# A change to a kernel

A Trainium2 kernel in Tile for eight cores. Each change is traced through the code before it is run; then its result is given, and at the end why.

## The inputs

From the reference program:

~~~python
kernel_name = 'mk_perceiver_d1_seqx_r2_e166c1'
~~~

The reference program's inputs, by name, type and shape, before any split over the cores:

~~~text
x: bfloat16 [4, 128, 512]
ctx_1024: bfloat16 [4, 2048, 512]
L0_xattn_Wq: bfloat16 [512, 512]
L0_xattn_bq: bfloat16 [512]
L0_xattn_Wk: bfloat16 [512, 512]
L0_xattn_bk: bfloat16 [512]
L0_xattn_Wv: bfloat16 [512, 512]
L0_xattn_bv: bfloat16 [512]
L0_xattn_Wo: bfloat16 [512, 512]
L0_xattn_bo: bfloat16 [512]
L0_attn_w_qkv: bfloat16 [1536, 512]
L0_attn_b_qkv: bfloat16 [1536]
L0_ffn_Wr: bfloat16 [512, 8]
L0_ffn_br: bfloat16 [8]
L0_ffn_W1: bfloat16 [8, 512, 1024]
L0_ffn_b1: bfloat16 [8, 1024]
L0_ffn_W2: bfloat16 [8, 1024, 512]
L0_ffn_b2: bfloat16 [8, 512]
~~~

## The kernel

This version passes the check below.

~~~python
import contextlib
import concourse.bass as bass
from concourse import mybir
from concourse.masks import make_identity
from concourse.kernels.custom_comms.operand import get_peer_info
from concourse.libnrt import PhysicalAddress
from concourse.replica_groups import get_hbm_peer, logical_to_physical_core_id
BF = mybir.dt.bfloat16
FH = mybir.dt.float16
F32 = mybir.dt.float32
I32 = mybir.dt.int32
ALU = mybir.AluOpType
ACTF = mybir.ActivationFunctionType
AX = mybir.AxisListType
ET = mybir.EngineType
EPS = 1e-5
ISQ = 1.0 / (32.0 ** 0.5)
ALL8 = ("core_a", "core_b", "hbm")
G8 = [list(range(8))]
ZHI, ZLO = 1e30, 1e-30
def input_shard_spec():
    return {
        "x": (("core_a", "core_b"), None, None),
        "ctx_1024": (("core_a", "core_b"), "hbm", None),
        "L0_ffn_W1": (ALL8, None, None),
        "L0_ffn_W2": (ALL8, None, None),
        "L0_ffn_b1": (ALL8, None),
    }
def kernel(tc, ins, outs):
    nc = tc.nc
    out = outs[0]
    x, ctx = ins["x"], ins["ctx_1024"]
    with contextlib.ExitStack() as es:
        sb = es.enter_context(tc.sbuf_pool(name="sb", bufs=1))
        wk = es.enter_context(tc.sbuf_pool(name="wk", bufs=3))
        ps = es.enter_context(tc.psum_pool(name="ps", bufs=1))
        def T(shape, dt, name):
            return sb.tile(shape, dt, name=name)
        def W(shape, dt):
            return ps.tile(shape, dt, name="w", tag="w", bufs=3)
        def B(tag, shape, dt):
            return ps.tile(shape, dt, name=tag, tag=tag)
        pid_s = nc.sync.partition_id()
        pid_v = nc.vector.partition_id()
        pid_a = nc.scalar.partition_id()
        wz = T([128, 512], BF, "wz")
        nc.vector.memset(wz[:], 0.0)
        onesq = T([128, 128], BF, "onesq")
        nc.vector.memset(onesq[:], 1.0)
        idb = T([128, 128], BF, "idb")
        make_identity(nc, idb[:])
        mhalf = T([128, 1], F32, "mhalf")
        nc.gpsimd.memset(mhalf[:], -0.5)
        iot = T([64, 8], F32, "iot")
        nc.gpsimd.iota(iot[:], pattern=[[1, 8]], base=0, channel_multiplier=0, allow_small_or_imprecise_dtypes=True)
        idh = T([128, 128], FH, "idh")
        nc.gpsimd.tensor_copy(idh[:], idb[:])
        idf = T([128, 128], F32, "idf")
        nc.gpsimd.tensor_copy(idf[:], idb[:])
        brow = T([128, 3, 512], BF, "brow")
        nc.gpsimd.memset(brow[:], 0.0)
        oE = T([128, 3, 512], BF, "oE")
        nc.gpsimd.memset(oE[:], 0.0)
        oL = T([16, 8, 512], BF, "oL")
        pre = T([128, 1], BF, "pre")
        nc.scalar.activation(pre[:], wz[:, 0:1], ACTF.Exp)
        def warm(n, w=512):
            pw = W([128, 512], F32)
            for _ in range(n):
                nc.tensor.matmul(pw[:, 0:w], wz[:, 0:128], wz[:, 0:w], start=True, stop=True)
        x_sb = T([128, 512], BF, "x_sb")
        cx = T([128, 8, 512], BF, "cx")
        wq = T([128, 4, 512], BF, "wq")
        wkk = T([128, 4, 512], BF, "wkk")
        wv = T([128, 4, 512], BF, "wv")
        wo = T([128, 4, 512], BF, "wo")
        wqn = T([128, 12, 512], BF, "wqn")
        xo = T([128, 512], BF, "xo")
        w1 = T([128, 4, 1024], BF, "w1")
        w2 = T([128, 8, 512], BF, "w2")
        wr = T([128, 4, 8], BF, "wr")
        rows = T([1, 3080], BF, "rows")
        bvb = T([128, 512], BF, "bvb")
        b2a = T([128, 512], BF, "b2a")
        nc.gpsimd.memset(b2a[:], 0.0)
        brb = T([64, 8], BF, "brb")
        GT = T([128, 64], BF, "GT")
        nc.gpsimd.memset(GT[:], 0.0)
        def kpn(w):
            return w.rearrange("(k p) n -> p k n", p=128)
        def ctl(eng, a, b):
            eng.dma_start(out=cx[:, a:b, :], in_=ctx[0, 128 * a:128 * b, :].rearrange("(t p) d -> p t d", p=128))
        nrow = {}
        def ldrow(eng, nm, src, o):
            eng.dma_start(out=rows[:, o:o + src.shape[-1]], in_=src)
            nrow[nm] = o
        ctl(nc.sync, 0, 2)
        nc.sync.dma_start(out=x_sb[:], in_=x[0])
        nc.sync.dma_start(out=wkk[:], in_=kpn(ins["L0_xattn_Wk"]))
        ldrow(nc.sync, "bk", ins["L0_xattn_bk"][:].unsqueeze(0), 0)
        nc.sync.dma_start(out=wq[:], in_=kpn(ins["L0_xattn_Wq"]))
        ctl(nc.sync, 2, 4)
        ldrow(nc.sync, "bq", ins["L0_xattn_bq"][:].unsqueeze(0), 512)
        nc.sync.dma_start(out=wv[:], in_=kpn(ins["L0_xattn_Wv"]))
        nc.sync.dma_start(out=bvb[:], in_=ins["L0_xattn_bv"][:].unsqueeze(0).broadcast_to([128, 512]))
        ctl(nc.sync, 4, 6)
        ctl(nc.sync, 6, 8)
        nc.sync.dma_start(out=wqn[:], in_=ins["L0_attn_w_qkv"].rearrange("(o p) d -> p o d", p=128))
        nc.sync.dma_start(out=wo[:], in_=kpn(ins["L0_xattn_Wo"]))
        jj = pid_s % 2
        nc.sync.dma_start(out=xo[0:64, :], in_=x[0, bass.ds(jj * 64, 64), :])
        nc.sync.dma_start(out=xo[64:128, :], in_=x[0].rearrange("(h j q) d -> j q h d", h=16, j=2)[bass.ds(jj, 1)])
        nc.sync.dma_start(out=brow[0:1, 0, :], in_=ins["L0_xattn_bo"][:].unsqueeze(0))
        nc.sync.dma_start(out=brow[0:1, 2, :], in_=ins["L0_xattn_bv"][:].unsqueeze(0))
        nc.sync.dma_start(out=brow[0:1, 1, :], in_=ins["L0_attn_b_qkv"][1024:1536].unsqueeze(0))
        nc.sync.dma_start(out=b2a[0:8, :], in_=ins["L0_ffn_b2"][:, :])
        ldrow(nc.sync, "bqk", ins["L0_attn_b_qkv"][0:1024].unsqueeze(0), 1024)
        ldrow(nc.sync, "b1", ins["L0_ffn_b1"][:], 2048)
        nc.sync.dma_start(out=brb[:], in_=ins["L0_ffn_br"][:].unsqueeze(0).broadcast_to([64, 8]))
        nc.sync.dma_start(out=w1[:], in_=kpn(ins["L0_ffn_W1"][0]))
        nc.sync.dma_start(out=w2[:], in_=kpn(ins["L0_ffn_W2"][0]))
        nc.sync.dma_start(out=wr[:], in_=kpn(ins["L0_ffn_Wr"]))
        def row(nm, a, n):
            o = nrow[nm]
            return rows[:, o + a:o + a + n]
        def cols(nm, n, name):
            t = T([128, n], F32, name)
            pb = W([128, n], F32)
            for c in range(n):
                nc.tensor.matmul(pb[:, c:c + 1], row(nm, 128 * c, 128), onesq[0:1, 0:1], start=True, stop=True)
            nc.scalar.copy(t[:], pb[:])
            return t
        def ln(srcs, n, dst, o=0, mid=None):
            w = 512 // len(srcs)
            st = wk.tile([128, 2, 6], F32, name="st")[o:o + n]
            mv = wk.tile([128, 2], F32, name="mv")[o:o + n]
            rs = wk.tile([128, 1], F32, name="rs")[o:o + n]
            ve = wk.tile([128, 1], F32, name="ve")[o:o + n]
            for i, src in enumerate(srcs):
                nc.vector.bn_stats(st[:, i, :], src)
            nc.vector.bn_aggr(mv, st[:, 0:len(srcs), :])
            nc.vector.tensor_scalar(ve, mv[:, 1:2], EPS, None, op0=ALU.add)
            nc.gpsimd.tensor_tensor(rs, ve, mhalf[o:o + n, :], op=ALU.pow)
            if mid:
                mid()
            if len(srcs) == 2:
                nm = wk.tile([128, 1], F32, name="nm")[o:o + n]
                nc.vector.scalar_tensor_tensor(nm, mv[:, 0:1], -1.0, rs, op0=ALU.mult, op1=ALU.mult)
                nc.scalar.activation(dst[1], srcs[1], ACTF.Identity, scale=rs, bias=nm)
            nc.vector.tensor_scalar(dst[0], srcs[0], mv[:, 0:1], rs, op0=ALU.subtract, op1=ALU.mult)
            return mv[:, 0:1], rs
        xn = T([128, 512], FH, "xn")
        xnT = T([128, 4, 128], FH, "xnT")
        qT = T([128, 4, 128], FH, "qT")
        cT = T([128, 4, 1024], BF, "cT")
        kT = T([128, 4, 1024], BF, "kT")
        Z = T([128, 7, 4, 4], F32, "Z")
        Z7 = T([128, 18], F32, "Z7")
        pv = B("pv", [128, 4, 128], F32)
        wT = T([128, 4, 1536], BF, "wT")
        def trans(i):
            p = W([128, 4, 128], BF)
            for k in range(4):
                nc.tensor.transpose(p[:, k, :], cx[:, i, k * 128:(k + 1) * 128], idb[:])
            (nc.scalar.copy if i == 0 else nc.vector.tensor_copy)(cT[:, :, i * 128:(i + 1) * 128], p[:])
        def wtrans(o, eng=None, tag=None):
            p = B(tag, [128, 4, 128], BF) if tag else W([128, 4, 128], BF)
            for k in range(4):
                nc.tensor.transpose(p[:, k, :], wqn[:, o, k * 128:(k + 1) * 128], idb[:])
            (nc.vector.tensor_copy if eng else nc.scalar.copy)(wT[:, :, o * 128:(o + 1) * 128], p[:])
        def kproj(t0, n, c, dve=False):
            p = W([128, n * 128], F32)
            sl = slice(t0 * 128, (t0 + n) * 128)
            for k in range(4):
                nc.tensor.matmul(p[:], wkk[:, k, c * 128:(c + 1) * 128], cT[:, k, sl], start=(k == 0), stop=(k == 3))
            if dve:
                nc.vector.tensor_scalar(kT[:, c, sl], p[:], bkc[:, c:c + 1], None, op0=ALU.add)
            else:
                nc.scalar.activation(kT[:, c, sl], p[:], ACTF.Identity, bias=bkc[:, c:c + 1])
        def scores(kt, exact=False):
            scs = [B(f"sc{r}", [128, 4, 128], F32) if r > 1 or not exact else W([128, 4, 128], F32) for r in range(4)]
            for c, r in [(c, 2 * h + r) for h in range(2) for c in range(4) for r in range(2)]:
                    nc.tensor.matmul(scs[r][:, c, :], kt[32 * r:32 * r + 32, c, :], qT[32 * r:32 * r + 32, c, :], start=True, stop=True)
            return scs
        def vproj(ct, bias=False):
            p = W([128, 512], F32)
            if bias:
                nc.tensor.matmul(p[:], onesq[:], brow[:, 2, :], start=True, stop=False)
            for k in range(4):
                nc.tensor.matmul(p[:], ct[:, k, :], wv[:, k, :], start=(k == 0 and not bias), stop=(k == 3))
            return p
        def add1(E, t1, a, b):
            nc.vector.tensor_tensor(t1[:, a:b], E[:, a:b, :, 0:64], E[:, a:b, :, 64:128], op=ALU.add)
        def add2(t1, t2, eng=nc.vector):
            eng.tensor_tensor(t2[:], t1[:, :, :, 0:32], t1[:, :, :, 32:64], op=ALU.add)
        def zred(t2, z):
            nc.vector.tensor_reduce(z, t2[:], axis=AX.X, op=ALU.add)
        def vbias(p):
            vb = wk.tile([128, 512], BF, name="vb", bufs=4)
            nc.vector.tensor_tensor(vb[:], p[:], bvb[:], op=ALU.add)
            return vb
        def vscale(vb, z, last=False):
            rz = wk.tile([128, 4, 4], F32, name="rz")
            nc.vector.reciprocal(rz[:], z)
            vs = wk.tile([128, 4, 4, 32], BF, name="vs", bufs=4)
            eng = nc.vector if last else nc.gpsimd
            eng.tensor_tensor(vs[:], vb[:].rearrange("p (c r d) -> p c r d", c=4, r=4), rz[:].rearrange("p r c -> p c r").unsqueeze(3).broadcast_to([128, 4, 4, 32]), op=ALU.mult)
            return vs
        def pvm(E, vs, first, last):
            for c in range(4):
                for r in range(4):
                    nc.tensor.matmul(pv[32 * r:32 * r + 32, c, :], vs[:, c, r, :], E[:, r, c, :], start=(first and c == 0), stop=last, tile_position=(0, 32 * r), skip_group_check=True)
        aS = T([128, 4, 128], FH, "aS")
        aO = T([128, 4, 128], FH, "aO")
        aR = T([128, 4, 128], FH, "aR")
        def evac(dst, ja, jv):
            pvr = pv[:].rearrange("p c (h j q) -> p c h j q", j=2, q=4)
            nc.scalar.copy(dst[:, :, 0:64], pv[:, :, bass.ds(ja * 64, 64)])
            nc.vector.tensor_copy(dst[:, :, 64:128].rearrange("p c (q h) -> p c h q", q=4), pvr[:, :, :, bass.ds(jv, 1), :].rearrange("p c h j q -> p c h (j q)"))
        PEQ = {ET.PE, ET.DVE, ET.Activation}
        with tc.manual_schedule(engines=PEQ):
            warm(9)
            trans(0)
            def mid():
                trans(1)
            bkc = cols("bk", 4, "bkc")
            ln([x_sb[:]], 128, [xn[:]], mid=mid)
            for c in range(4):
                kproj(0, 2, c)
            pt = W([128, 4, 128], FH)
            for k in range(4):
                nc.tensor.transpose(pt[:, k, :], xn[:, k * 128:(k + 1) * 128], idh[:])
            nc.vector.tensor_copy(xnT[:], pt[:])
            trans(2)
            trans(3)
            bqc = cols("bq", 4, "bqc")
            pq = W([128, 4, 128], F32)
            for c in range(4):
                for k in range(4):
                    nc.tensor.matmul(pq[:, c, :], wq[:, k, c * 128:(c + 1) * 128], xnT[:, k, :], start=(k == 0), stop=(k == 3))
            nc.vector.tensor_tensor(qT[:], pq[:], bqc[:].unsqueeze(2).broadcast_to([128, 4, 128]), op=ALU.add)
            kproj(2, 2, 0)
            kproj(2, 2, 1)
            VA = 5
            Es, t2s, ps_, vbs, vss = {}, {}, {}, {}, {}
            def zof(i):
                return Z[:, i] if i < 7 else Z7[:, 1:17].rearrange("p (a b) -> p a b", a=4)
            def sc(i):
                E = Es[i] = wk.tile([128, 4, 4, 128], BF, name="E", bufs=6)
                scs = scores(kT[:, :, i * 128:(i + 1) * 128])
                for r in range(4):
                    nc.scalar.activation(E[:, r], scs[r][:], ACTF.Exp, scale=ISQ)
            def vp(i):
                ps_[i] = vproj(cT[:, :, i * 128:(i + 1) * 128], bias=(i >= VA))
                if i >= VA:
                    vbs[i] = wk.tile([128, 512], BF, name="vb", bufs=4)
                    nc.scalar.copy(vbs[i][:], ps_[i][:])
            def dv(i):
                t1 = wk.tile([128, 4, 4, 64], BF, name="t1")
                t2 = t2s[i] = wk.tile([128, 4, 4, 32], BF, name="t2")
                if i < 7:
                    add1(Es[i], t1, 0, 4)
                else:
                    add1(Es[i], t1, 0, 2)
                if i:
                    zred(t2s[i - 1], zof(i - 1))
                if i == 7:
                    add1(Es[i], t1, 2, 4)
                    nc.vector.tensor_reduce(Z7[:, 0:1], Z[:].rearrange("p a b c -> p (a b c)"), axis=AX.X, op=ALU.min)
                add2(t1, t2, nc.vector if i == 7 else nc.gpsimd)
                if i:
                    vss[i - 1] = vscale(vbs[i - 1], zof(i - 1))
                if i < VA:
                    vbs[i] = vbias(ps_[i])
            def PV(i):
                pvm(Es[i], vss[i], first=(i == 0), last=(i == 7))
            sc(0)
            kproj(2, 2, 2, True)
            kproj(2, 2, 3, True)
            trans(4)
            trans(5)
            sc(1)
            trans(6)
            trans(7)
            vp(0)
            dv(0)
            kproj(4, 4, 0)
            sc(2)
            kproj(4, 4, 1)
            vp(1)
            dv(1)
            sc(3)
            pj = T([64, 3], F32, "pj")
            nc.vector.tensor_copy(pj[:, 0:1], iot[:, bass.ds(pid_v, 1)])
            nc.vector.tensor_copy(pj[:, 1:2], iot[:, bass.ds(pid_v % 2, 1)])
            nc.vector.tensor_copy(pj[:, 2:3], iot[:, bass.ds((pid_v + 1) % 2, 1)])
            kproj(4, 4, 2)
            kproj(4, 4, 3)
            vp(2)
            dv(2)
            sc(4)
            pja = T([64, 2], F32, "pja")
            nc.scalar.copy(pja[:, 0:1], iot[:, bass.ds(pid_a % 2, 1)])
            nc.scalar.copy(pja[:, 1:2], iot[:, bass.ds((pid_a + 1) % 2, 1)])
            PV(0)
            vp(3)
            dv(3)
            sc(5)
            PV(1)
            vp(4)
            dv(4)
            sc(6)
            PV(2)
            vp(5)
            dv(5)
            sc(7)
            PV(3)
            vp(6)
            dv(6)
            PV(4)
            vp(7)
            dv(7)
            PV(5)
            for o, tag in ((0, "sc2"), (1, "sc3"), (2, None)):
                wtrans(o, 0, tag)
            nc.vector.tensor_reduce(Z7[:, 17:18], Z[:].rearrange("p a b c -> p (a b c)"), axis=AX.X, op=ALU.max)
            zred(t2s[7], zof(7))
            PV(6)
            wtrans(3)
            vss[7] = vscale(vbs[7], zof(7), last=True)
            zz = T([128, 2], F32, "zz")
            nc.vector.tensor_reduce(zz[:, 0:1], Z7[:, 1:18], axis=AX.X, op=ALU.max)
            nc.vector.tensor_reduce(zz[:, 1:2], Z7[:, 0:17], axis=AX.X, op=ALU.min)
            zb = T([128, 1], F32, "zb")
            nc.vector.tensor_scalar(zb[:], zz[:, 0:1], ZHI, None, op0=ALU.is_gt)
            bad = T([128, 1], BF, "bad")
            nc.vector.scalar_tensor_tensor(bad[:], zz[:, 1:2], ZLO, zb[:], op0=ALU.is_lt, op1=ALU.add)
            PV(7)
            pf = W([1, 1], F32)
            nc.tensor.matmul(pf[:], bad[:], onesq[:, 0:1], start=True, stop=True)
            fl = T([1, 1], I32, "fl")
            nc.vector.tensor_scalar(fl[:], pf[:], 0.5, None, op0=ALU.is_gt)
            evac(aS, (pid_a + 1) % 2, (pid_v + 1) % 2)
            X1a = B("sc0", [128, 256], F32)
            X1b = B("sc1", [128, 256], F32)
            for X, n0 in ((X1a, 0), (X1b, 256)):
                nc.tensor.matmul(X[:], idb[:], xo[:, n0:n0 + 256], start=True, stop=False, skip_group_check=True)
                nc.tensor.matmul(X[:], onesq[:], brow[:, 0, n0:n0 + 256], start=False, stop=False, skip_group_check=True)
            warm(3)
        wrf = T([128, 4, 8], F32, "wrf")
        nc.gpsimd.tensor_copy(wrf[:], wr[:])
        sel = T([128, 4, 4, 16], BF, "sel")
        nc.gpsimd.memset(sel[:], 0.0)
        flv = nc.values_load(fl[0:1, 0:1], engines=(ET.PE, ET.DVE, ET.Activation, ET.Pool, ET.SP), min_val=0, max_val=1)
        with tc.If(flv != 0):
            nc.tensor.matmul(pv[:].rearrange("p a b -> p (a b)"), wz[:, 0:128], wz[:], start=True, stop=False, skip_group_check=True)
            with tc.For_i(0, 8) as i:
                kS = wk.tile([128, 4, 128], BF, name="kS", bufs=1)
                cS = wk.tile([128, 4, 128], BF, name="cS", bufs=1)
                nc.vector.tensor_copy(kS[:], kT[:, :, bass.ds(i * 128, 128)])
                nc.vector.tensor_copy(cS[:], cT[:, :, bass.ds(i * 128, 128)])
                scs = scores(kS, exact=True)
                E = wk.tile([128, 4, 4, 128], BF, name="E", bufs=6)
                for r in range(4):
                    m = wk.tile([128, 4], F32, name="smax")
                    d = wk.tile([128, 4, 128], F32, name="sdif", bufs=1)
                    nc.vector.tensor_reduce(m[:], scs[r][:], axis=AX.X, op=ALU.max)
                    nc.vector.tensor_tensor(d[:], scs[r][:], m[:].unsqueeze(2).broadcast_to([128, 4, 128]), op=ALU.subtract)
                    nc.scalar.activation(E[:, r], d[:], ACTF.Exp, scale=ISQ)
                p = vproj(cS)
                zx = wk.tile([128, 4, 4], F32, name="zx")
                t1 = wk.tile([128, 4, 4, 64], BF, name="t1")
                t2 = wk.tile([128, 4, 4, 32], BF, name="t2")
                add1(E, t1, 0, 4)
                add2(t1, t2)
                zred(t2, zx[:])
                pvm(E, vscale(vbias(p), zx[:]), False, False)
            evac(aS, (pid_a + 1) % 2, (pid_v + 1) % 2)
            evac(aO, pid_a % 2, pid_v % 2)
        with tc.collective(replica_groups=G8, shared_outs=[aR[:]], sems=1, alternate_barrier_sems=True) as cc:
            (sem,) = cc.sems
            for arm in tc.SwitchCoreId([ET.Pool], n=128):
                peer = get_hbm_peer(arm.pa)
                cc.remote_dma(aR[:], aS[:], remote_sem=sem, pid=peer.peer_pid, routing_id=peer.peer_routing_id, dma_engine_mask=peer.peer_dma_mask)
            cc.wait_inc(sem, 16, acquire=[aR[:]])
        with tc.manual_schedule(engines={ET.PE, ET.DVE, ET.Activation}):
            evac(aO, pid_a % 2, pid_v % 2)
            bqkc = cols("bqk", 8, "bqkc")
            wtrans(4, 1, "sc2")
            wtrans(5, 1, "sc3")
            for src, X, n0 in [(aO, X1a, 0), (aO, X1b, 256), (aR, X1a, 0), (aR, X1b, 256)]:
                for c in range(4):
                    nc.tensor.matmul(X[:], src[:, c, :], wo[:, c, n0:n0 + 256], start=False, stop=(src is aR and c == 3), skip_group_check=True)
            def mid():
                for o, eng, tag in ((6, 0, "sc2"), (9, 1, "sc3"), (7, 0, None), (10, 1, None)):
                    wtrans(o, eng, tag)
            h1a = T([64, 256], BF, "h1a")
            h1b = T([64, 256], BF, "h1b")
            ln([X1a[0:64, :], X1b[0:64, :]], 64, [h1a[:], h1b[:]], mid=mid)
            warm(2)
            hT = T([128, 4, 64], BF, "hT")
            p = W([128, 4, 64], BF)
            for k in range(4):
                nc.tensor.transpose(p[:, k, :], (h1a, h1b)[k // 2][:, (k % 2) * 128:(k % 2) * 128 + 128], idb[0:64, 0:64])
            nc.vector.tensor_copy(hT[:], p[:])
            wtrans(8, 0, "sc2")
            wtrans(11, 0, "sc3")
            qk2 = [T([128, 2, 2, 64], BF, f"qk2{hf}") for hf in range(2)]
            for hf in range(2):
                p = W([128, 2, 2, 64], F32)
                for qk in range(2):
                    for c2 in range(2):
                        o = 4 * qk + 2 * hf + c2
                        for k in range(4):
                            nc.tensor.matmul(p[:, qk, c2, :], wT[:, k, o * 128:(o + 1) * 128], hT[:, k, :], start=(k == 0), stop=(k == 3))
                nc.vector.tensor_tensor(qk2[hf][:], p[:], bqkc[:].rearrange("p (q f c) -> p f q c", q=2, f=2)[:, hf].unsqueeze(3).broadcast_to([128, 2, 2, 64]), op=ALU.add)
            Ps, sums, exps = [], [], []
            for r in range(4):
                sc2 = W([128, 2, 64], F32) if r == 1 else B(("pv", "", "sc2", "sc3")[r], [128, 2, 64], F32)
                for c in range(4):
                    half = c % 2
                    nc.tensor.matmul(sc2[64 * half:64 * half + 64, c // 2, :], qk2[c // 2][32 * r:32 * r + 32, 0, c % 2, :], qk2[c // 2][32 * r:32 * r + 32, 1, c % 2, :], start=True, stop=True, tile_position=(32 * r, 64 * half), skip_group_check=True)
                m2 = wk.tile([128, 2], F32, name="m2", bufs=4)
                P = wk.tile([128, 2, 64], BF, name="P", bufs=4)
                rs2 = wk.tile([128, 2], F32, name="rs2", bufs=4)
                nc.vector.tensor_reduce(m2[:], sc2[:], axis=AX.X, op=ALU.max)
                if r < 2:
                    nm2 = wk.tile([128, 2], F32, name="nm2", bufs=4)
                    nc.vector.tensor_scalar(nm2[:], m2[:], -ISQ, None, op0=ALU.mult)
                    for c2 in range(2):
                        nc.scalar.activation(P[:, c2, :], sc2[:, c2, :], ACTF.Exp, scale=ISQ, bias=nm2[:, c2:c2 + 1], accum_out=rs2[:, c2:c2 + 1])
                else:
                    dd = wk.tile([128, 2, 64], F32, name="dd")
                    nc.vector.tensor_tensor(dd[:], sc2[:], m2[:].unsqueeze(2).broadcast_to([128, 2, 64]), op=ALU.subtract)
                    nc.scalar.activation(P[:], dd[:], ACTF.Exp, scale=ISQ)
                Ps.append((P, rs2))
            va = T([64, 512], BF, "va")
            pw = W([64, 512], F32)
            for k in range(4):
                nc.tensor.matmul(pw[:], hT[:, k, :], wT[:, k, 1024:1536], start=(k == 0), stop=False)
            nc.tensor.matmul(pw[:], onesq[:, 0:64], brow[:, 1, :], start=False, stop=True)
            warm(2)
            nc.scalar.copy(va[:], pw[:])
            PTs, Pns = [], []
            for r in range(4):
                P, rs2 = Ps[r]
                if r >= 2:
                    nc.vector.tensor_reduce(rs2[:], P[:], axis=AX.X, op=ALU.add)
                rr2 = wk.tile([128, 2], F32, name="rr2", bufs=4)
                nc.vector.reciprocal(rr2[:], rs2[:])
                Pn = wk.tile([128, 2, 64], BF, name="Pn", bufs=4)
                (nc.gpsimd if r < 2 else nc.vector).tensor_tensor(Pn[:], P[:], rr2[:].unsqueeze(2).broadcast_to([128, 2, 64]), op=ALU.mult)
                Pns.append(Pn)
            for hf in range(2):
                pp = W([64, 4, 128], BF)
                for r2 in range(2):
                    for c2 in range(2):
                        nc.tensor.transpose(pp[:, r2 * 2 + c2, :], Pns[2 * hf + r2][:, c2, :], idb[:])
                    if hf and not r2:
                        warm(1)
                PT = T([64, 4, 128], BF, f"PT{hf}")
                (nc.scalar.copy if hf == 0 else nc.vector.tensor_copy)(PT[:], pp[:])
                PTs.append(PT)
            oC = T([32, 16, 4, 4, 4], BF, "oC")
            for r0, r1, eng in ((0, 2, nc.scalar.copy), (2, 3, nc.scalar.copy), (3, 4, nc.vector.tensor_copy)):
                p = W([32, 16, 4, 4, r1 - r0], F32)
                for r in range(r0, r1):
                    for c in range(4):
                        h = 4 * c + r
                        nc.tensor.matmul(p[:, :, :, c, r - r0].rearrange("d u q -> d q u"), va[:, 32 * h:32 * h + 32], PTs[r // 2][:, (r % 2) * 2 + c // 2, 64 * (c % 2):64 * (c % 2) + 64], start=True, stop=True, skip_group_check=True)
                if r0 == 0:
                    warm(1)
                eng(oC[:, :, :, :, r0:r1].rearrange("d u q c r -> d (u q c) r"), p[:].rearrange("d u q c r -> d (u q c) r"))
            warm(2)
            for u in range(16):
                nc.tensor.matmul((X1a, X1b)[u // 8][64:128, 32 * (u % 8):32 * (u % 8) + 32], oC[:, u].rearrange("d q c r -> d (q c r)"), idb[0:32, 0:32], start=False, stop=True, tile_position=(0, 64), skip_group_check=True)
            warm(7)
            t16 = [T([128, 256], BF, f"t16{i}") for i in range(2)]
            mu2, rs_2 = ln([X1a[64:128, :], X1b[64:128, :]], 64, [t16[0][64:128, :], t16[1][64:128, :]], 64)
            p = W([128, 4, 64], BF)
            for k in range(4):
                nc.tensor.transpose(p[:, k, :], t16[k // 2][64:128, (k % 2) * 128:(k % 2) * 128 + 128], idb[64:128, 64:128])
            tT = [T([128, 4, 32], BF, f"tT{h}") for h in range(2)]
            for h in range(2):
                nc.vector.tensor_copy(tT[h][:], p[:, :, 32 * h:32 * h + 32])
            t32 = T([128, 512], F32, "t32")
            for X, n0 in ((X1a, 0), (X1b, 256)):
                nc.vector.tensor_scalar(t32[64:128, n0:n0 + 256], X[64:128, :], mu2, rs_2, op0=ALU.subtract, op1=ALU.mult)
            b1f = cols("b1", 8, "b1f")
            warm(3)
            p = W([128, 4, 64], F32)
            for k in range(4):
                nc.tensor.transpose(p[:, k, :], t32[64:128, k * 128:(k + 1) * 128], idf[64:128, 64:128])
            tTf = T([128, 4, 64], F32, "tTf")
            nc.vector.tensor_copy(tTf[:], p[:])
            du = T([64, 16], F32, "du")
            dt4 = T([64, 4], F32, "dt4")
            m16 = T([128, 16], F32, "m16")
            nc.vector.tensor_reduce(du[:], idf[0:64, 0:64].rearrange("p (t u) -> p u t", u=16), axis=AX.X, op=ALU.add)
            nc.vector.tensor_reduce(dt4[:], idf[0:64, 0:64].rearrange("p (t u) -> p t u", u=16), axis=AX.X, op=ALU.add)
            nc.vector.tensor_reduce(m16[:], idf[:].rearrange("p (r u) -> p u r", u=16), axis=AX.X, op=ALU.add)
        tA = [T([128, 8, 128], BF, f"tA{h}") for h in range(2)]
        lg = T([64, 8], F32, "lg")
        mx = T([64, 8], F32, "mx")
        ix = T([64, 8], mybir.dt.uint32, "ix")
        ixf = T([64, 1], F32, "ixf")
        ex = T([64, 8], F32, "ex")
        se = T([64, 1], F32, "se")
        Gt = T([64, 8], F32, "Gt")
        GA = T([64, 8, 8], F32, "GA")
        hm = T([128, 8, 512], BF, "hm")
        ftags = ["pv", "sc2", "sc3"]
        def hpart(n):
            h, m = divmod(n, 8)
            p = B(ftags[n % 3], [128, 256], F32)
            for k in range(4):
                rhs = tA[h][:].rearrange("p R (k t u) -> p k t R u", k=4, t=2)[:, k]
                nc.tensor.matmul(p[:], w1[:, k, m * 128:(m + 1) * 128], rhs, start=(k == 0), stop=(k == 3))
            dst = hm[:, m, 256 * h:256 * h + 256]
            if n % 2 == 0:
                nc.scalar.activation(dst, p[:], ACTF.Relu, bias=b1f[:, m:m + 1])
            else:
                nc.vector.tensor_scalar(dst, p[:], b1f[:, m:m + 1], 0.0, op0=ALU.add, op1=ALU.max)
        mq = tc.manual_schedule(engines={ET.PE})
        mq.__enter__()
        with tc.collective(replica_groups=G8, shared_outs=[tA[0][:], tA[1][:], GA[:]], sems=3) as cc:
            incs = [cc.remote_dma_broadcast_einops(tA[h][:], tT[h][:].rearrange("p k t -> p (k t)"), remote_sem=cc.sems[h], repeat="R p f -> S p R f") for h in range(2)]
            cc.wait_inc(cc.sems[0], incs[0], acquire=[tA[0][:]])
            hpart(0)
            p = W([64, 8], F32)
            for k in range(4):
                nc.tensor.matmul(p[:], tTf[:, k, :], wrf[:, k, :], start=(k == 0), stop=(k == 3))
            nc.vector.tensor_tensor(lg[:], p[:], brb[:], op=ALU.add)
            nc.vector.max(mx[:], lg[:])
            nc.vector.max_index(ix[:], mx[:], lg[:])
            nc.vector.tensor_copy(ixf[:], ix[:, 0:1])
            nc.vector.tensor_scalar(ex[:], lg[:], mx[:, 0:1], None, op0=ALU.subtract)
            nc.scalar.activation(ex[:], ex[:], ACTF.Exp)
            nc.vector.tensor_reduce(se[:], ex[:], axis=AX.X, op=ALU.add)
            nc.vector.reciprocal(se[:], se[:])
            nc.vector.tensor_scalar(Gt[:], iot[:], ixf[:], se[:], op0=ALU.is_equal, op1=ALU.mult)
            for n in range(1, 8):
                hpart(n)
            incs.append(cc.remote_dma_broadcast_einops(GA[:], Gt[:], remote_sem=cc.sems[2], repeat="R p f -> S p R f"))
            cc.wait_inc(cc.sems[1], incs[1], acquire=[tA[1][:]])
            cc.wait_inc(cc.sems[2], incs[2], acquire=[GA[:]])
            for n in range(8, 16):
                if n == 12:
                    pg = W([8, 64], F32)
                    nc.tensor.transpose(pg[:], Gt[:], idf[0:64, 0:64])
                    nc.vector.tensor_copy(GT[0:8, :], pg[:])
                hpart(n)
        for t in range(4):
            nc.gpsimd.tensor_copy(sel[:, t, t, :], m16[:])
        L = T([64, 8, 16], F32, "L")
        nc.vector.tensor_tensor(L[:], GA[:, :, bass.ds(pid_v, 1)].broadcast_to([64, 8, 16]), du[:].unsqueeze(1).broadcast_to([64, 8, 16]), op=ALU.mult)
        g = T([128, 4], F32, "g")
        rb = T([128, 4, 512], BF, "rb")
        of = [T([128, 512], BF, f"of{i}") for i in range(2)]
        pieces = [(0, 0, 512), (1, 0, 512), (2, 0, 512), (3, 0, 384), (3, 384, 512)]
        tags = ["sc2", "sc3", "pv", "sc2", "sc3"]
        def collect(cc, rows, src, dst, sem):
            for arm in tc.SwitchCoreId([ET.Pool], n=256):
                def pa(r):
                    k = arm.logical - arm.logical % 8 + r
                    return PhysicalAddress.from_phys(logical_to_physical_core_id(k, arm.node_id_4), node_id=arm.node_id_4)
                r = arm.logical % 8
                peer = get_peer_info(arm.pa, pa(0))
                slot = 4 * (r % 2) + r // 2
                for i, q in enumerate(rows):
                    d = dst[16 * slot:16 * slot + 16, i, :] if len(rows) > 1 else dst[16 * slot:16 * slot + 16, :]
                    cc.remote_dma(d, src[64 + 16 * q:80 + 16 * q, :], remote_sem=sem, pid=peer.peer_pid, routing_id=peer.peer_routing_id, dma_engine_mask=peer.peer_dma_mask)
                if r == 0:
                    inc = sum(len(rows) * bin(get_peer_info(pa(i), pa(0)).peer_dma_mask).count("1") for i in range(8))
                    cc.wait_inc(sem, inc, acquire=[dst[:]])
        with tc.collective(replica_groups=G8, shared_outs=[rb[:], oE[:], oL[:]], sems=7, alternate_barrier_sems=True) as cc:
            incs = []
            def add(n):
                tt, a, b = pieces[n]
                cc.wait_inc(cc.sems[n], incs[n], acquire=[rb[:, tt:tt + 1, a:b]])
                for X, n0 in ((X1a, 0), (X1b, 256)):
                    lo, hi = max(a, n0), min(b, n0 + 256)
                    if lo < hi:
                        nc.tensor.matmul(X[64:128, lo - n0:hi - n0], sel[:, tt].rearrange("p a b -> p (a b)"), rb[:, tt, lo:hi], start=False, stop=True, tile_position=(0, 64), skip_group_check=True)
            def out_rows(o):
                nc.scalar.copy(o[64:128, 0:256], X1a[64:128, :])
                nc.vector.tensor_copy(o[64:128, 256:512], X1b[64:128, :])
            for n, (tt, a, b) in enumerate(pieces):
                ys = T([128, 1, b - a], BF, f"ys{n}")
                p = B(tags[n], [128, b - a], F32)
                for m in range(8):
                    nc.tensor.matmul(p[:], hm[:, m, tt * 128:(tt + 1) * 128], w2[:, m, a:b], start=(m == 0), stop=(m == 7))
                if n == 0:
                    pg = W([128, 4], F32)
                    nc.tensor.matmul(pg[:], L[:].rearrange("p a b -> p (a b)"), dt4[:], start=True, stop=True)
                    nc.vector.tensor_copy(g[:], pg[:])
                    for X, n0 in ((X1a, 0), (X1b, 256)):
                        nc.tensor.matmul(X[64:128, :], GT[:], b2a[:, n0:n0 + 256], start=False, stop=True, tile_position=(0, 64), skip_group_check=True)
                if n % 2:
                    nc.scalar.activation(ys[:, 0, :], p[:], ACTF.Copy, scale=g[:, tt:tt + 1])
                else:
                    nc.vector.tensor_scalar(ys[:, 0, :], p[:], g[:, tt:tt + 1], None, op0=ALU.mult)
                incs.append(cc.remote_dma_broadcast_einops(rb[:, tt:tt + 1, a:b], ys[:], remote_sem=cc.sems[n], rearrange="R (S u) t n -> S (R u) t n", sizes={"u": 16}))
            for n in range(3):
                add(n)
            out_rows(of[0])
            collect(cc, (0, 1, 2), of[0], oE, cc.sems[5])
            add(3)
            add(4)
            out_rows(of[1])
            inc = cc.remote_dma_broadcast_einops(oL[:], of[1][112:128, :], remote_sem=cc.sems[6], repeat="R p f -> S p R f")
            cc.wait_inc(cc.sems[6], inc, acquire=[oL[:]])
        mq.__exit__(None, None, None)
        ov = out[:, :, :].rearrange("b (h j q) d -> j (b h) (q d)", j=2, q=4)
        nc.sync.dma_start(out=ov[:, :, 0:1536], in_=oE[:].rearrange("p q f -> p (q f)"))
        ol = out[:, :, :].rearrange("b (h j q) d -> q j h b d", j=2, q=4)[3]
        for j, eng in ((0, nc.scalar), (1, nc.sync)):
            eng.dma_start(out=ol[j], in_=oL[:].rearrange("p (b j) f -> j p b f", j=2)[j])
~~~

## The check

Each version is built for the chip and then run in the instruction-level simulator with its race detector on. The run must end, and the outputs must be finite and agree with the reference within bounds. A version can fail by a data race, a semaphore race, a deadlock, NaN or inf, wrong values, a read of memory that it has not written, or a refusal by the build. The simulator fills memory that was never written with NaN and refuses most reads of bytes that still belong to an earlier tile. Tile gives a tile its slot at its first write; tiles of one tag take their slots in the order in which the code first writes them, while other ready work may be reordered; a deadlock over slots is found when the kernel is built.

## Change 1, to the kernel above

~~~diff
--- before.py
+++ after.py
@@ -210,13 +210,13 @@
             for c in range(4):
                 for r in range(4):
                     nc.tensor.matmul(pv[32 * r:32 * r + 32, c, :], vs[:, c, r, :], E[:, r, c, :], start=(first and c == 0), stop=last, tile_position=(0, 32 * r), skip_group_check=True)
-        aS = T([128, 4, 128], FH, "aS")
-        aO = T([128, 4, 128], FH, "aO")
-        aR = T([128, 4, 128], FH, "aR")
+        aS = T([128, 2, 4, 64], FH, "aS")
+        aO = T([128, 2, 4, 64], FH, "aO")
+        aR = T([128, 2, 4, 64], FH, "aR")
         def evac(dst, ja, jv):
             pvr = pv[:].rearrange("p c (h j q) -> p c h j q", j=2, q=4)
-            nc.scalar.copy(dst[:, :, 0:64], pv[:, :, bass.ds(ja * 64, 64)])
-            nc.vector.tensor_copy(dst[:, :, 64:128].rearrange("p c (q h) -> p c h q", q=4), pvr[:, :, :, bass.ds(jv, 1), :].rearrange("p c h j q -> p c h (j q)"))
+            nc.scalar.copy(dst[:, 0], pv[:, :, bass.ds(ja * 64, 64)])
+            nc.vector.tensor_copy(dst[:, 1].rearrange("p c (q h) -> p c h q", q=4), pvr[:, :, :, bass.ds(jv, 1), :].rearrange("p c h j q -> p c h (j q)"))
         PEQ = {ET.PE, ET.DVE, ET.Activation}
         with tc.manual_schedule(engines=PEQ):
             warm(9)
@@ -390,7 +390,7 @@
             wtrans(5, 1, "sc3")
             for src, X, n0 in [(aO, X1a, 0), (aO, X1b, 256), (aR, X1a, 0), (aR, X1b, 256)]:
                 for c in range(4):
-                    nc.tensor.matmul(X[:], src[:, c, :], wo[:, c, n0:n0 + 256], start=False, stop=(src is aR and c == 3), skip_group_check=True)
+                    nc.tensor.matmul(X[:], src[:, :, c, :], wo[:, c, n0:n0 + 256], start=False, stop=(src is aR and c == 3), skip_group_check=True)
             def mid():
                 for o, eng, tag in ((6, 0, "sc2"), (9, 1, "sc3"), (7, 0, None), (10, 1, None)):
                     wtrans(o, eng, tag)
~~~

### Trace

1. The diff, hunk by hunk.
 - The tiles aS, aO and aR go from [128, 4, 128] to [128, 2, 4, 64], FH, in pool "sb" with bufs=1 and their own names.
 - In `evac`, the ScalarE destination becomes `dst[:, 0]` and the VectorE destination `dst[:, 1]`. The sources in the `pv` bank are untouched.
 - In the projection loop, the stationary operand becomes `src[:, :, c, :]`. The outputs X1a (tag "sc0") and X1b (tag "sc1") and the moving operand `wo` keep their form.
 - No semaphore, pool tag or PSUM bank changes.

2. Space. The old row is 4·128·2 = 1024 bytes; the new row is 2·4·64·2 = 1024 bytes. Nothing grows.

3. ScalarE half of `evac`. `dst[:, 0]` is [128, 4, 64], elements 0..255 of the row. The source `pv[:, :, bass.ds(ja * 64, 64)]` is [128, 4, 64], with c stepping 128 fp32. Element (c, s) lands at 64c + s: c=0 at 0..63, c=3 at 192..255. The shapes match, and fp16 into SBUF has no word rule, since the narrow-write rule concerns PSUM outputs.

4. VectorE half. `dst[:, 1]` is elements 256..511. `rearrange("p c (q h) -> p c h q", q=4)` splits 64 into q=4 (step 16) and h=16 (step 1), giving [128, 4, 16, 4] with c at step 64. The source takes j=jv from `(h j q)` and gives [128, 4, 16, 4]. Element (c, h, q) lands at 256 + 64c + 16q + h: (0,0,0) at 256, (1,5,2) at 256+64+32+5 = 357, and (3,15,3) at 511. The pattern has partition plus three free dims, as many as before; only the c step went from 128 to 64.

5. Are all 512 elements written before a read? ScalarE fills 0..255 and VectorE fills 256..511, disjoint and complete. `evac(aS, ...)` in the scheduled block precedes the remote DMA. `evac(aO, ...)` precedes the projection loop, and both evacuations are repeated in the `If`. No gap remains for the NaN fill.

6. Could the two engines now collide in PSUM? Both still read the one `pv` bank at the same addresses. The Trainium skill's PSUM page says two engines reading one bank and quadrant collide. The reads and the tile that Tile tracks are unchanged, and Tile orders any same-bank pair of two engines within a tensor. The split destination removes no dependency on `pv`.

7. The exchange. `cc.remote_dma(aR[:], aS[:], ...)` passes two whole tiles of equal shape, 128 partitions of 1024 contiguous bytes. Dim 0 alone carries partitions. The layout agrees at both ends because every core runs the same `evac`. `cc.wait_inc(sem, 16, acquire=[aR[:]])` counts the same DMA with the same engine mask, and `shared_outs=[aR[:]]` names the whole tile.

8. Values of the projection. `src[:, :, c, :]` is [128, 2, 64]: step 256 count 2, then step 1 count 64, 128 columns. Column m<64 reads 64c + m, the first half; column m≥64 reads 256 + 64c + (m−64), the second half. For c=0 that is 0..63 and 256..319; for c=3, 192..255 and 448..511. Previously `src[:, c, :]` gave the first half in columns 0..63 and the second in 64..127. Output partitions 0..63 and 64..127 of X1a and X1b receive the same rows, matching xo's two halves.

9. Is a stationary operand with two free dims accepted? Other multi-dimensional stationaries are flattened first, such as `sel[:, tt].rearrange("p a b -> p (a b)")` and `L[:].rearrange(...)`; here the two dims cannot merge, since the outer step is 256 against an inner run of 64. The SBUF page describes an operand as one start address plus step/count pairs over up to four dims, and measures later-dim steps on stationary operands. Partition step is one row, and 256 fits the 16-bit step. The contraction is 128 partitions on both sides, and the column count 128 equals X's partitions. The fast-weight-load constraint quotes one column step; the Trainium skill does not say what happens with a two-level pattern. The builder's matmul check is not printed, so this stays a residual risk, not a finding.

10. Accumulation flags. `start=False` and `stop=(src is aR and c == 3)` are unchanged, and the object identity test still holds because `src` is the tile. X1a and X1b were opened by the idb matmuls.

11. Weighing. No race, wait or value fault appears. The riskiest new access is the two-level stationary read `src[:, :, c, :]`; its column order closes through step 8 and its encoding through step 9's step/count pairs. The leading alternative is a build refusal of that operand. The forecast is a pass.

Verdict before the run: it passes the check (chance of passing: 77 in 100).

### Result

The version was refused by the build.

~~~text
AssertionError: matmul: the stationary operand (lhsT) lowers to [[512, 128], [256, 2], [1, 64]], which must be a [K, M] pattern with exactly one free dimension (got 3 dims including the partition dim); slice or rearrange lhsT so its free dims merge (the compiler back end: "RHS AP can only have one free dimension")
~~~

## Trying a fix

The message asks for a stationary operand with exactly one free dimension. In `src[:, :, c, :]` on a [128, 2, 4, 64] tile, the row holds 512 elements, the halves lie 4·64 = 256 apart, and each run is 64 long: [[512, 128], [256, 2], [1, 64]]. The two free dims cannot merge, because 256 is not 64. The change's projection line set this off; step 9 named it only as a residual risk. A repair can give each matmul one run of 64 columns. Splitting it by half, with outputs `X[0:64, :]` and `X[64:128, :]`, keeps the new layout and both contiguous destinations in `evac`. Restoring the old tile shape would undo the change. No other printed matmul reads aO or aR.

~~~diff
--- before.py
+++ after.py
@@ -391,5 +391,6 @@
             for src, X, n0 in [(aO, X1a, 0), (aO, X1b, 256), (aR, X1a, 0), (aR, X1b, 256)]:
                 for c in range(4):
-                    nc.tensor.matmul(X[:], src[:, :, c, :], wo[:, c, n0:n0 + 256], start=False, stop=(src is aR and c == 3), skip_group_check=True)
+                    for s in range(2):
+                        nc.tensor.matmul(X[64 * s:64 * s + 64, :], src[:, s, c, :], wo[:, c, n0:n0 + 256], start=False, stop=(src is aR and c == 3), tile_position=(0, 64 * s), skip_group_check=True)
             def mid():
                 for o, eng, tag in ((6, 0, "sc2"), (9, 1, "sc3"), (7, 0, None), (10, 1, None)):
~~~

Each `src[:, s, c, :]` is [128, 64] with step 1, so the refusal goes. Half s fills partitions 64s to 64s + 63, the same rows as before. The idb matmuls set the bits on all 128 partitions, so `start=False` still adds. The `GT` matmul already uses 128 rows, 64 columns and position (0, 64). The count rises from 16 to 32 matmuls, without new space. A later objection to the four-dim tiles in the exchange remains a small risk. Chance of passing: 91 in 100.

The patched version passed the check.

The build now accepts the operand, and the run ends with outputs inside the bounds; the patched version was not run on a chip. The patch cures the fault and keeps both contiguous halves in `evac`. It gives up the single 128-column stationary operand for two of 64 columns, 32 matmuls in place of 16. The printed code shows no other place to mend.

## Why change 1 failed

The rule that decides the case comes from the builder's own message: a stationary operand is a [K, M] pattern with one free dimension. Two dims like these, of counts 2 and 64, count as one only when the outer step equals the inner count times the inner step. Before the change `src[:, c, :]` on a [128, 4, 128] tile was one run of 128, which protected this matmul. The refused build leaves no program, so nothing reaches a chip.

The trace in hindsight. Step 9 went wrong. It worked out that "the two dims cannot merge, since the outer step is 256 against an inner run of 64", noticed that `sel[:, tt].rearrange("p a b -> p (a b)")` and `L[:].rearrange(...)` are flattened first, and then accepted the operand on the SBUF page's general account of step/count pairs. That account describes how an operand is encoded, which is a different question from what this builder's matmul accepts.

The printed code pointed the other way: the stationaries it writes are single runs or flattened views, while multi-dim patterns appear on the moving side (`rhs` in `hpart`) and on outputs. Step 11 named the refusal as the leading alternative but let step 9 outweigh it. Steps 5 and 8 hold: the patched version keeps the same tile layout, and each of its two matmuls writes the rows that step 8 assigned to that half.

To carry over. When a layout change adds a free dim to a matmul's stationary operand, check that its free dims merge into one (outer step equal to inner count times inner step); the general operand encoding does not show that the builder accepts two.
